# A change to a kernel

A Trainium2 kernel in raw Bass. Each change is traced through the code before it is run; then its result is given, and at the end why.

## The inputs

From the reference program:

~~~python
kernel_name = 'mk_gps_d1_gnn_r8_819f4f'
~~~

The reference program's inputs, by name, type and shape:

~~~text
x: float32 [6250, 256]
src: int32 [100000]
dst: int32 [100000]
L0_gnn_Wq: float32 [256, 256]
L0_gnn_Wk: float32 [256, 256]
L0_gnn_Wv: float32 [256, 256]
L0_gnn_Wo: float32 [256, 256]
L0_gnn_gamma: float32 [256]
L0_gnn_beta: float32 [256]
L0_mix_Wqkv: float32 [256, 768]
L0_mix_Wout: float32 [256, 256]
L0_mix_gamma: float32 [256]
L0_ffn_attention_mask: float32 [8, 1, 1, 512]
L0_ffn_wr: float32 [256, 1]
L0_ffn_br: float32 [1]
L0_ffn_w1: float32 [256, 1024]
L0_ffn_b1: float32 [1024]
L0_ffn_w2: float32 [1024, 256]
L0_ffn_b2: float32 [256]
~~~

## The kernel

This version passes the check below. Parts that the changes do not touch are left out, as marked.

~~~python
from contextlib import ExitStack
import numpy as np
import concourse.bass as bass
from concourse import mybir
F32 = mybir.dt.float32
I32 = mybir.dt.int32
ALU = mybir.AluOpType
ACT = mybir.ActivationFunctionType
AX = mybir.AxisListType.X
P = 128
N, D = 6250, 256
E = 100000
HEADS, DH = 8, 32
FF = 4 * D
NB = -(-N // P)
# ... lines 16 to 18 left out
GROUP = 16
STEPS = -(-(TILES + NB - 1) // GROUP) * GROUP
TURNS = STEPS // GROUP
SROWS = -(-STEPS // P)
CHUNKS = P // HEADS
CLEN = STEPS * P // CHUNKS
SCALE = float(DH) ** -0.5
# ... lines 26 to 29 left out
AW = D + HEADS
class Tally:
    def __init__(self, eng, sem):
        self.eng, self.sem, self.base, self.n, self.turn, self.per = eng, sem, 0, 0, None, 0
# ... lines 34 to 36 left out
    def inc(self, ins):
        ins.then_inc(self.sem, 1)
        self.n += 1
    def wait(self):
        self.eng.wait_ge(self.sem, self.now())
    def link(self, ins):
        self.inc(ins)
# ... lines 44 to 59 left out
def setup_phase(nc, m, a):
# ... lines 61 to 79 left out
    with ExitStack() as ctx:
        sem = lambda n: m.sem(n)
        PT = ctx.enter_context(nc.psum_tensor("PT", [P, 4, 512], F32))
        PC = ctx.enter_context(nc.psum_tensor("PC", [P, 512], F32))
        w_in, e_in, rows_in, end_set, end_in = (sem(n) for n in ("w_in", "e_in", "rows_in", "end_set", "end_in"))
        x_in = [sem(f"x_in{k}") for k in range(PARTS)]
        made, chain, counted, stat_var, stat_std = (sem(n) for n in (
            "const_made", "setup_chain", "counts_summed", "stat_var", "stat_std"))
# ... lines 88 to 236 left out
def projection_phase(nc, m, a):
    X = m.R1[:, 0:NB * D]
    QB = m.R2[:, 0:NB * D]
    XN = m.slots[:, 0:2 * D].rearrange("p (u c) -> p u c", u=2)
    XT = m.slots[:, 512:512 + 2 * D].rearrange("p (u k t) -> p u k t", u=2, k=2)
    KS = m.slots[:, 1024:1024 + 2 * D].rearrange("p (u c) -> p u c", u=2)
    MK = m.slots[:, 1536:1536 + 2 * D].rearrange("p (u c) -> p u c", u=2)
    TOP = m.slots[:, 2048:2048 + D]
    TOPT = m.slots[:, 2304:2306]
    DIAG = m.slots[:, 2560:2560 + D].rearrange("p (k c) -> p k c", k=2)
    last = NB // 2
    with ExitStack() as ctx:
        sem = lambda n: [m.sem(f"{n}{u}") for u in range(2)]
        PX = ctx.enter_context(nc.psum_tensor("PX", [P, 2, 512], F32))
        PP = ctx.enter_context(nc.psum_tensor("PP", [P, 2, 2, 512], F32))
# ... lines 252 to 259 left out
        def _(sp):
# ... lines 261 to 273 left out
            with sp.Fori(1, last) as i:
# ... lines 275 to 282 left out
        def _(act):
            def copy_x(i, u):
                act.wait_ge(turned[u], i + 1)
                act.wait_ge(x_free[u], i + 1)
                nc.scalar.activation(XT[:, u, :, :], PX[:, u, 0:D].rearrange("p (k t) -> p k t", k=2), ACT.Copy).then_inc(xt_made[u], 1)
            def copies(i, u, first=False):
                act.wait_ge(done[u], i + 1)
                nc.scalar.activation(QB[:, ds((i * 2 + u) * D, D)], PP[:, u, 0, 0:D], ACT.Copy).then_inc(copied[u], 1)
                if not first:
                    act.wait_ge(k_stored[u], i * 32)
                nc.scalar.activation(KS[:, u, :], PP[:, u, 0, D:2 * D], ACT.Copy).then_inc(copied[u], 1)
                if not first:
                    act.wait_ge(maxed[u], i + 0)
                nc.scalar.activation(MK[:, u, :], PP[:, u, 1, 0:D], ACT.Copy).then_inc(copied[u], 1)
# ... lines 297 to 306 left out
            with act.Fori(1, last) as i:
# ... lines 308 to 319 left out
        def _(pe):
            def turn(i, u):
                pe.wait_ge(xn_made[u], i + 1)
                for k in range(2):
                    ins = nc.tensor.transpose(PX[:, u, k * P:(k + 1) * P], XN[:, u, k * P:(k + 1) * P], m.ident[:, :])
                ins.then_inc(turned[u], 1)
            def project(i, u, first=False):
# ... lines 327 to 329 left out
                for c, n in ((0, 512), (1, 256)):
                    for k in range(2):
                        ins = nc.tensor.matmul(PP[:, u, c, 0:n], XT[:, u, k, :], m.WP[:, k, c * 512:c * 512 + n],
                                               start=(k == 0), stop=(k == 1))
                ins.then_inc(done[u], 1)
# ... lines 335 to 339 left out
            with pe.Fori(1, last) as i:
# ... lines 341 to 346 left out
            for k in range(2):
                ins = nc.tensor.transpose(PX[:, 0, k * P:(k + 1) * P], TOP[:, k * P:(k + 1) * P], m.ident[:, :])
            ins.then_inc(top_turned, 1)
            pe.wait_ge(diag_made, 2)
            for k in range(2):
                ins = nc.tensor.matmul(PX[:, 1, k * P:(k + 1) * P], m.ones[:, :], DIAG[:, k, :], start=True, stop=True)
            ins.then_inc(spread, 1)
        @block.vector
        def _(dve):
# ... lines 356 to 372 left out
            with dve.Fori(0, last - 1) as i:
# ... lines 374 to 388 left out
def score_phase(nc, m, a):
# ... lines 390 to 395 left out
    OH = take(16 * P).rearrange("p (h j e) -> p h j e", h=2, j=8)
# ... lines 397 to 399 left out
    XT = take(D).rearrange("p (k t) -> p k t", k=2)
    MK = take(D)
    VQ = take(2 * D)
    MV = take(2 * P + 2).rearrange("p (k w) -> p k w", k=2)
    KX = take(D)
    QM = take(D)
    QR = take(2 * HEADS).rearrange("p (s h) -> p s h", s=2)
    SUM = take(2 * P + 2).rearrange("p (k w) -> p k w", k=2)
    SAME, RDEN = take(P), take(2)
    CTX, CTXT = (take(2 * P).rearrange("p (k c) -> p k c", k=2) for _ in range(2))
    MIX = NB
    with ExitStack() as ctx:
        sem = lambda n: m.sem(n)
        PQ = ctx.enter_context(nc.psum_tensor("PQ", [P, 4, 512], F32))
        PT = ctx.enter_context(nc.psum_tensor("PTS", [P, 512], F32))
        PM = ctx.enter_context(nc.psum_tensor("PMX", [P, 2, 512], F32))
        PC = ctx.enter_context(nc.psum_tensor("PCX", [P, 512], F32))
# ... lines 417 to 420 left out
        mulled, scored = sem("s_mulled"), sem("s_scored")
# ... lines 422 to 435 left out
        def _(sp):
# ... lines 437 to 460 left out
            with sp.Fori(0, MIX - 1) as i:
                turn(i, True, True)
            turn(MIX - 1, True, False)
            for i in range(MIX, TURNS - 1):
# ... lines 465 to 468 left out
        def _(pool):
            nc.gpsimd.memset(SAME, 0.0).then_inc(same, 1)
            for g in range(P // DH):
                pool.wait_ge(same, g + 1)
                nc.gpsimd.memset(SAME[g * DH:(g + 1) * DH, g * DH:(g + 1) * DH], 1.0).then_inc(same, 1)
            def gather(i, first):
                for h in range(2):
                    pool.wait_ge(idx_made[h], i + 1)
                    for j in range(8 * h, 8 * h + 8):
                        if j % 2 == 0 and not first:
                            pool.wait_ge(mulled, i * 8 + j // 2 - 7)
# ... lines 480 to 485 left out
            with pool.Fori(1, TURNS) as i:
                gather(i, False)
        @block.scalar
        def _(act):
            def store(i, h, first):
# ... lines 491 to 493 left out
                nc.scalar.activation(ST[:, h, :], PT[0:P // 2, h * P:(h + 1) * P], ACT.Copy).then_inc(copied[h], 1)
                act.wait_ge(copied[h], i + 1)
                act.dma_start(half_rows(m.score_d, i, h), ST[:, h, :]).then_inc(stored[h], 16)
            def mix(i, n, first):
# ... lines 498 to 503 left out
                nc.scalar.activation(VQ, PM[:, 0, :], ACT.Copy).then_inc(vq_made, 1)
                if not first:
                    act.wait_ge(ctx_out, i + 0)
                nc.scalar.activation(MV[:, :, 0:P], PM[:, 1, 0:D].rearrange("p (k c) -> p k c", k=2), ACT.Copy).then_inc(mv_made, 1)
# ... lines 508 to 514 left out
            with act.Fori(2, MIX - 1) as i:
# ... lines 516 to 519 left out
            with act.Fori(MIX - 1, TURNS) as i:
                store(i - 1, 1, False)
                store(i, 0, False)
            store(TURNS - 1, 1, False)
            for h in range(2):
                act.wait_ge(stored[h], 16 * TURNS)
        @block.tensor
        def _(pe):
# ... lines 528 to 535 left out
            def project(i, first):
# ... lines 537 to 540 left out
                for c, n in ((0, 512), (1, 256)):
                    for k in range(2):
                        ins = nc.tensor.matmul(PM[:, c, 0:n], XT[:, k, :], m.WP[:, k, 768 + c * 512:768 + c * 512 + n],
                                               start=(k == 0), stop=(k == 1))
                ins.then_inc(projected, 1)
            def context(i, n, first):
# ... lines 547 to 550 left out
                for k in range(2):
                    ins = nc.tensor.matmul(PC[:, k * (P + 1):(k + 1) * (P + 1)], KX[0:n, k * P:(k + 1) * P], MV[0:n, k, :],
                                           start=True, stop=True)
                ins.then_inc(ctx_out, 1)
            def expand(i, first, n):
                for j in range(GROUP):
# ... lines 557 to 562 left out
                    if j % 2 == 0 and (g >= 4 or not first):
                        pe.wait_ge(mulled, i * 8 + g - 3)
                    ins = nc.tensor.matmul(PQ[:, g % 4, (j % 2) * D:(j % 2 + 1) * D], OH[:, j // 8, j % 8, :],
                                           QB[:, ds(block_of[j % 8] * D, D)], start=True, stop=True)
                    if j % 2:
                        ins.then_inc(q_out[g % 4], 1)
# ... lines 569 to 575 left out
            with pe.Fori(2, MIX - 1) as i:
                expand(i, False, P)
            expand(MIX - 1, False, NLAST)
            with pe.Fori(MIX, TURNS) as i:
                expand(i, False, 0)
            turn(TURNS - 1, 1, False)
            pe.wait_ge(ctx_made, 2)
            for k in range(2):
                ins = nc.tensor.transpose(PM[:, 0, k * P:(k + 1) * P], CTX[:, k, :], m.ident[:, :])
            ins.then_inc(ctx_turned, 1)
            pe.wait_ge(ctxt_made, 1)
            for k in range(2):
                ins = nc.tensor.matmul(PM[:, 1, k * D:(k + 1) * D], CTXT[:, k, :], m.Wout[:, k, :], start=True, stop=True)
            ins.then_inc(m_made, 1)
        @block.vector
        def _(dve):
            t = Tally(dve, chain)
            head = lambda x: x.rearrange("p (h d) -> p h d", h=HEADS)
            over = lambda x: x.rearrange("p (h o) -> p h o", o=1).broadcast_to([P, HEADS, DH])
# ... lines 595 to 597 left out
            def index(i, h):
                nc.vector.tensor_copy(m.IDX[:, 8 * h:8 * h + 8], m.SRC[:, ds(i * GROUP + 8 * h, 8)]).then_inc(idx_made[h], 1)
            def multiply(i, g, first):
                dve.wait_ge(q_out[g % 4], i * 2 + g // 4 + 1)
                dve.wait_ge(k_in[2 * g], (i + 1) * 16)
                dve.wait_ge(k_in[2 * g + 1], (i + 1) * 16)
                if g >= 2 or not first:
                    dve.wait_ge(scored, i * 8 + g - 1)
                nc.vector.tensor_tensor(PR[:, g % 2, :], PQ[:, g % 4, :], KG[:, 2 * g:2 * g + 2, :].rearrange("p j c -> p (j c)"),
                                        ALU.mult).then_inc(mulled, 1)
            def add_up(i, g, first):
                dve.wait_ge(mulled, i * 8 + g + 1)
                if g % 4 == 0 and not first:
                    dve.wait_ge(turned[g // 4], i + 0)
                nc.vector.tensor_reduce(SC[:, g // 4, (g % 4) * 2 * HEADS:(g % 4 + 1) * 2 * HEADS],
                                        PR[:, g % 2, :].rearrange("p (n d) -> p n d", d=DH), AX, ALU.add).then_inc(scored, 1)
            def mix(i, g, first):
# ... lines 615 to 619 left out
                if g == 3:
                    dve.wait_ge(vq_made, i + 1)
                    t.link(nc.vector.tensor_reduce(QR[:, 0, :], head(VQ[:, D:2 * D]), AX, ALU.max))
                    if not first:
                        dve.wait_ge(qs_stored, i * 16)
                    nc.vector.tensor_tensor(head(QM), head(VQ[:, D:2 * D]), over(QR[:, 0, :]), ALU.subtract).then_inc(q_sub, 1)
                if g == 5:
                    dve.wait_ge(q_exp, i + 1)
                    t.link(nc.vector.tensor_reduce(QR[:, 1, :], head(QM), AX, ALU.add))
                    t.link(nc.vector.reciprocal(QR[:, 1, :], QR[:, 1, :]))
                    nc.vector.scalar_tensor_tensor(out=head(QM), in0=head(QM), scalar=SCALE, in1=over(QR[:, 1, :]),
# ... lines 631 to 636 left out
            def turn(i, first, last, block):
                for g in range(8):
                    multiply(i, g, first)
# ... lines 640 to 643 left out
                    if g == 4 and not last:
                        index(i + 1, 0)
# ... lines 646 to 650 left out
                if not last:
                    index(i + 1, 1)
            index(0, 0)
            index(0, 1)
# ... lines 655 to 658 left out
            with dve.Fori(1, MIX) as i:
# ... lines 660 to 662 left out
            for i in range(MIX, TURNS):
                turn(i, False, i == TURNS - 1, False)
# ... lines 665 to 668 left out
            dve.wait_ge(same, P // DH + 1)
# ... lines 670 to 676 left out
def softmax_phase(nc, m, a):
    S, KEY = m.R1[:, 0:CLEN], m.R1[:, CLEN:2 * CLEN]
# ... lines 679 to 681 left out
    MSK = m.slots[:, 1280:1280 + 2 * CHUNKS]
    TOP = m.slots[:, 1344:1346]
    with ExitStack() as ctx:
        sem = lambda n: m.sem(n)
        s_in, key_in, end_made, end_out, ends_in = (sem(n) for n in ("m_sin", "m_kin", "m_end", "m_eout", "m_ein"))
        chain, diff, exped, ex_out = (sem(n) for n in ("m_chain", "m_diff", "m_exp", "m_xout"))
        block = ctx.enter_context(nc.Block())
        @block.sync
        def _(sp):
            for h in range(HEADS):
                sp.dma_start(KEY[h * CHUNKS:(h + 1) * CHUNKS, :],
                             m.key_rows[:, :].rearrange("s e -> (s e)").rearrange("(c l) -> c l", c=CHUNKS)).then_inc(key_in, 16)
            sp.dma_start(S, m.score_d[:, :].rearrange("h (c l) -> (h c) l", c=CHUNKS)).then_inc(s_in, 16)
            sp.wait_ge(end_made, 2)
            sp.dma_start(m.end_d[:, :], END).then_inc(end_out, 16)
            sp.wait_ge(end_out, 16)
            for h in range(HEADS):
                sp.dma_start(ENDS[h * CHUNKS:(h + 1) * CHUNKS, :],
                             m.end_d[h * CHUNKS:(h + 1) * CHUNKS, :].rearrange("c k -> (c k)").rearrange("(o n) -> o n", o=1)
                             .broadcast_to([CHUNKS, 4 * CHUNKS])).then_inc(ends_in, 16)
            sp.wait_ge(exped, 1)
            sp.dma_start(m.ex_d[:, :].rearrange("h (c l) -> (h c) l", c=CHUNKS), S).then_inc(ex_out, 16)
            sp.wait_ge(ex_out, 16)
        @block.scalar
        def _(act):
            act.wait_ge(diff, 1)
            nc.scalar.activation(S, S, ACT.Exp, scale=SCALE).then_inc(exped, 1)
        @block.vector
        def _(dve):
            t = Tally(dve, chain)
            dve.wait_ge(key_in, 16 * HEADS)
            t.inc(nc.vector.memset(CUT[:, 0:1], -BIG))
            t.inc(nc.vector.memset(CUT[:, CLEN:CLEN + 1], -BIG))
            t.link(nc.vector.tensor_tensor(CUT[:, 1:CLEN], KEY[:, 1:CLEN], KEY[:, 0:CLEN - 1], ALU.not_equal))
            t.link(nc.vector.tensor_scalar(CUT[:, 1:CLEN], CUT[:, 1:CLEN], -BIG, None, ALU.mult))
            dve.wait_ge(s_in, 16)
            t.link(nc.vector.tensor_tensor_scan(M, CUT[:, 0:CLEN], S, -BIG, ALU.add, ALU.max))
            t.link(nc.vector.tensor_tensor_scan(M[:, ::-1], CUT[:, 1:CLEN + 1][:, ::-1], M[:, ::-1], -BIG, ALU.add, ALU.max))
            nc.vector.tensor_copy(END[:, 0:2], M[:, 0:CLEN:CLEN - 1]).then_inc(end_made, 1)
            nc.vector.tensor_copy(END[:, 2:4], KEY[:, 0:CLEN:CLEN - 1]).then_inc(end_made, 1)
            dve.wait_ge(ends_in, 16 * HEADS)
            ends = ENDS.rearrange("p (c v k) -> p c v k", v=2, k=2)
            msk = MSK.rearrange("p (c k) -> p c k", k=2)
            for e in range(2):
                t.link(nc.vector.tensor_scalar(msk, ends[:, :, 1, :], END[:, 2 + e:3 + e], -BIG, ALU.not_equal, ALU.mult))
                t.link(nc.vector.tensor_tensor(msk, msk, ends[:, :, 0, :], ALU.add))
                t.link(nc.vector.tensor_reduce(TOP[:, e:e + 1], MSK, AX, ALU.max))
            for e in range(2):
                t.link(nc.vector.tensor_scalar(CUT[:, 0:CLEN], KEY, END[:, 2 + e:3 + e], -BIG, ALU.not_equal, ALU.mult))
                t.link(nc.vector.scalar_tensor_tensor(out=M, in0=CUT[:, 0:CLEN], scalar=TOP[:, e:e + 1], in1=M,
                                                      op0=ALU.add, op1=ALU.max))
            nc.vector.tensor_tensor(S, S, M, ALU.subtract).then_inc(diff, 1)
def aggregate_phase(nc, m, a):
    ACC = m.R1
    VG = m.slots.rearrange("p (j c) -> p j c", j=GROUP)
    OH = m.R2[:, 0:16 * P].rearrange("p (h j e) -> p h j e", h=2, j=8)
    WV = m.R2[:, 2048:2048 + GROUP * AW].rearrange("p (j c) -> p j c", j=GROUP)
    XT = m.R2[0:P // 2, 6400:6400 + 2 * P].rearrange("p (h e) -> p h e", h=2)
    EX = m.R2[:, 6656:6656 + P].rearrange("p (h n) -> p h n", h=2)
    at = [6784]
    def take(n):
        at[0] += n
        return m.R2[:, at[0] - n:at[0]]
    QI, XI, Z, H, XB = (take(D) for _ in range(5))
    QT = take(D).rearrange("p (k t) -> p k t", k=2)
    BST, ST, SD = take(8)[:, 0:6], take(2), take(2)[:, 0:1]
    assert NB + 2 < TURNS
    with ExitStack() as ctx:
        sem = lambda n: m.sem(n)
        PA = ctx.enter_context(nc.psum_tensor("PACC", [P, 4, 512], F32))
        PT = ctx.enter_context(nc.psum_tensor("PTG", [P, 2, 512], F32))
        passed, passed_v = sem("g_passed"), sem("g_passed_v")
        x_in = [sem(f"g_xin{h}") for h in range(2)]
        turned = [sem(f"g_turned{h}") for h in range(2)]
        zeroed, mulled, hot, summed, added = (sem(n) for n in ("g_zero", "g_mulled", "g_hot", "g_summed", "g_added"))
        idx_made = [sem(f"g_idx{h}") for h in range(2)]
        v_in = [sem(f"g_v{j}") for j in range(GROUP)]
        w_made = [sem(f"g_w{h}") for h in range(2)]
        PZT = ctx.enter_context(nc.psum_tensor("PZT", [P, 512], F32))
        PZM = ctx.enter_context(nc.psum_tensor("PZM", [P, 512], F32))
# ... lines 762 to 768 stand in the diff
                for h in range(2):
# ... lines 770 to 776 stand in the diff
                            out=VG[:, j, :], out_offset=None, in_=m.v_d[:, :],
                            in_offset=bass.IndirectOffsetOnAxis(ap=m.IDX[:, j:j + 1], axis=0)).then_inc(v_in[j], 16)
            gather(0, True)
            with pool.Fori(1, TURNS) as i:
                gather(i, False)
        @block.sync
        def _(sp):
            def load(i, h):
                sp.dma_start(XT[:, h, :], half_rows(m.ex_d, i, h)).then_inc(x_in[h], 16)
            def loads(i):
                for h in range(2):
                    sp.wait_ge(turned[h], i + 1)
                    load(i + 1, h)
            def load_q(b):
                sp.dma_start(QI, m.qs_d[ds(b * P, P), :]).then_inc(q_in, 16)
            def store_z(b):
                sp.wait_ge(z_made, b + 1)
                sp.dma_start(m.z_d[ds(b * P, P), :], Z).then_inc(z_out, 16)
            load(0, 0)
            load(0, 1)
            load_q(0)
            sp.dma_start(XI, a.x[0:P, :]).then_inc(zx_in, 16)
            loads(0)
            sp.wait_ge(z_turned, 1)
            load_q(1)
            with sp.Fori(1, NB - 1) as i:
                loads(i)
                sp.wait_ge(z_turned, i + 1)
                load_q(i + 1)
                store_z(i - 1)
                sp.dma_start(XI, a.x[ds(i * P, P), :]).then_inc(zx_in, 16)
            loads(NB - 1)
            store_z(NB - 2)
            sp.dma_start(XI[0:NLAST, :], a.x[(NB - 1) * P:N, :]).then_inc(zx_in, 16)
            loads(NB)
            store_z(NB - 1)
            with sp.Fori(NB + 1, TURNS - 1) as i:
                loads(i)
            sp.wait_ge(z_out, 16 * NB)
        @block.scalar
        def _(act):
# ... lines 818 to 828 stand in the diff
            def copy_q(b):
                act.wait_ge(z_turned, b + 1)
                nc.scalar.activation(QT, PZT[:, 0:D].rearrange("p (k t) -> p k t", k=2), ACT.Copy).then_inc(z_copied, 1)
# ... lines 832 to 848 stand in the diff
                pe.wait_ge(x_in[h], (i + 1) * 16)
                if not first:
                    pe.wait_ge(w_made[h], i * 2)
                pe.sem_inc(passed, 1)
                nc.tensor.transpose(PT[:, h, 0:P // 2], XT[:, h, :], m.ident[0:P // 2, 0:P // 2]).then_inc(turned[h], 1)
            def turn_q(b, first):
                pe.wait_ge(q_in, (b + 1) * 16)
                if not first:
                    pe.wait_ge(z_copied, b + 0)
                for k in range(2):
                    ins = nc.tensor.transpose(PZT[:, k * P:(k + 1) * P], QI[:, k * P:(k + 1) * P], m.ident[:, :])
                ins.then_inc(z_turned, 1)
            def mix(b, first):
                pe.wait_ge(z_copied, b + 1)
                if not first:
                    pe.wait_ge(z_taken, b + 0)
                for k in range(2):
                    ins = nc.tensor.matmul(PZM[:, 0:D], QT[:, k, :], m.Wmix[:, k, :], start=(k == 0), stop=(k == 1))
                ins.then_inc(z_mixed, 1)
            def sums(i, first, last, z):
                for j in range(GROUP):
                    if z and j == 3:
                        turn_q(i, first)
                    if z and j == 12:
                        mix(i, first)
                    if j % 8 == 0:
                        pe.wait_ge(hot, i * 2 + j // 8 + 1)
                        pe.wait_ge(w_made[j // 8], i * 2 + 2)
# ... lines 877 to 883 stand in the diff
                                     start=True, stop=True).then_inc(summed, 1)
                if not last:
                    turn(i + 1, 1, False)
            turn(0, 0, True)
            turn(0, 1, True)
            sums(0, True, False, True)
            with pe.Fori(1, NB) as i:
                sums(i, False, False, True)
            with pe.Fori(NB, TURNS - 1) as i:
                sums(i, False, False, False)
            sums(TURNS - 1, False, True, False)
        @block.vector
        def _(dve):
            t = Tally(dve, chain)
            def z_stats(b):
                dve.wait_ge(z_mixed, b + 1)
                t.link(nc.vector.bn_stats(BST, PZM[:, 0:D]))
                dve.sem_inc(passed_v, 1)
                nc.vector.bn_aggr(ST, BST).then_inc(z_var, 1)
            def z_finish(b, first):
                dve.wait_ge(z_std, b + 1)
                dve.wait_ge(z_var, b + 1)
                t.link(nc.vector.reciprocal(SD, SD))
                nc.vector.scalar_tensor_tensor(out=H, in0=PZM[:, 0:D], scalar=ST[:, 0:1], in1=m.rows[:, 2, :],
                                               op0=ALU.subtract, op1=ALU.mult).then_inc(z_taken, 1)
                dve.wait_ge(zx_in, (b + 1) * 16)
                t.link(nc.vector.tensor_tensor(XB, XI, m.rows[:, 1, :], ALU.add))
                dve.wait_ge(z_taken, b + 1)
                if not first:
                    dve.wait_ge(z_out, b * 16)
                nc.vector.scalar_tensor_tensor(out=Z, in0=H, scalar=SD, in1=XB,
                                               op0=ALU.mult, op1=ALU.add).then_inc(z_made, 1)
            def index(i, h):
                nc.vector.tensor_copy(m.IDX[:, 8 * h:8 * h + 8], m.SRC[:, ds(i * GROUP + 8 * h, 8)]).then_inc(idx_made[h], 1)
            def hots(i, h):
                nc.vector.tensor_tensor(OH[:, h, :, :], m.iota_row[:, :].rearrange("p (o n) -> p o n", o=1).broadcast_to([P, 8, P]),
                                        m.REL[:, ds(i * GROUP + 8 * h, 8)].rearrange("p (j o) -> p j o", o=1).broadcast_to([P, 8, P]),
                                        ALU.is_equal).then_inc(hot, 1)
            def multiply(i, g):
                dve.wait_ge(v_in[2 * g], (i + 1) * 16)
                dve.wait_ge(v_in[2 * g + 1], (i + 1) * 16)
                if g % 4 == 0:
                    dve.wait_ge(w_made[g // 4], i * 2 + 2)
                nc.vector.tensor_tensor(
                    WV[:, 2 * g:2 * g + 2, 0:D].rearrange("p j (h d) -> p j h d", d=DH),
                    VG[:, 2 * g:2 * g + 2, :].rearrange("p j (h d) -> p j h d", d=DH),
                    EX[:, g // 4, (g % 4) * 2 * HEADS:(g % 4 + 1) * 2 * HEADS].rearrange("p (j h o) -> p j h o", j=2, o=1)
                    .broadcast_to([P, 2, HEADS, DH]), ALU.mult).then_inc(mulled, 1)
            def add(i, j, b, first):
                dve.wait_ge(summed, i * GROUP + j + 1)
                if j or not first:
                    dve.wait_ge(added, i * GROUP + j)
                nc.vector.tensor_tensor(ACC[:, ds(b * AW, AW)], ACC[:, ds(b * AW, AW)], PA[:, j % 4, 0:AW],
                                        ALU.add).then_inc(added, 1)
            def turn(i, first, last, z):
# ... lines 939 to 945 stand in the diff
                        z_finish(i - 1, z == 1)
                    if g % 4 == 1:
                        block_of = blocks_of(nc, m, mybir.EngineType.DVE, i, g // 4)
                    if g:
                        add(i, 2 * g - 2, block_of[(2 * g - 2) % 8], first)
                        add(i, 2 * g - 1, block_of[(2 * g - 1) % 8], first)
                    if g == 4 and not last:
                        index(i + 1, 0)
                        hots(i + 1, 0)
                if not last:
                    index(i + 1, 1)
                add(i, GROUP - 2, block_of[6], False)
                add(i, GROUP - 1, block_of[7], False)
            nc.vector.memset(ACC[:, 0:NB * AW], 0.0).then_inc(zeroed, 1)
            dve.wait_ge(zeroed, 1)
            index(0, 0)
            index(0, 1)
            hots(0, 0)
            turn(0, True, False, 0)
            turn(1, False, False, 1)
            with dve.Fori(2, NB + 1) as i:
                t.enter(i - 2, 3)
                turn(i, False, False, 2)
                t.leave(NB - 1)
            with dve.Fori(NB + 1, TURNS - 1) as i:
                turn(i, False, False, 0)
            turn(TURNS - 1, False, True, 0)
def output_phase(nc, m, a):
    ACC = m.R1
    XT = m.R2[:, 0:2 * NB * P].rearrange("p (k t) -> p k t", k=2)
    SL = m.slots
    XI = SL[:, 0:2 * D].rearrange("p (u c) -> p u c", u=2)
    NI = SL[:, 512:512 + 2 * D].rearrange("p (u c) -> p u c", u=2)
    AI = SL[:, 1024:1024 + 4 * D].rearrange("p (u c) -> p u c", u=2)
    AT = SL[:, 2048:2048 + 4 * D].rearrange("p (u k t) -> p u k t", u=2, k=4)
    Y = m.EX[:, 0:2 * D].rearrange("p (u c) -> p u c", u=2)
    G = m.EX[:, 512:512 + 2 * D].rearrange("p (u c) -> p u c", u=2)
    H = m.EX[:, 1024:1024 + 2 * D].rearrange("p (u c) -> p u c", u=2)
    X1 = m.EX[:, 1536:1536 + 2 * D].rearrange("p (u c) -> p u c", u=2)
    X2 = m.EX[:, 2048:2048 + 2 * D].rearrange("p (u c) -> p u c", u=2)
    JUNK = m.EX[:, 2560:2560 + D]
    DEN = m.EX[:, 2816:2816 + 2 * HEADS].rearrange("p (u h) -> p u h", u=2)
    BST = m.EX[:, 2880:2880 + 36].rearrange("p (u k c) -> p u k c", u=2, k=3)
    ST = m.EX[:, 2944:2944 + 12].rearrange("p (u k c) -> p u k c", u=2, k=3)
    SD = m.EX[:, 2976:2976 + 8].rearrange("p (u k) -> p u k", u=2)
    with ExitStack() as ctx:
        sem = lambda n: [m.sem(f"{n}{u}") for u in range(2)]
        PT = ctx.enter_context(nc.psum_tensor("POT", [P, 2, 512], F32))
        PO = ctx.enter_context(nc.psum_tensor("POO", [P, 2, 512], F32))
        PX = ctx.enter_context(nc.psum_tensor("POX", [P, 2, 512], F32))
        x_in, at_made, turned, at_copied, o_made = (sem(n) for n in ("o_xin", "o_at", "o_turned", "o_copied", "o_made"))
        n_in, q_in = sem("o_nin"), sem("o_qin")
        var1, std1, var2, std2 = (sem(n) for n in ("o_var1", "o_std1", "o_var2", "o_std2"))
        x2_made, x2_turned, x2_copied = (sem(n) for n in ("o_x2", "o_x2t", "o_x2c"))
        chain, passed = m.sem("o_chain"), m.sem("o_passed")
        block = ctx.enter_context(nc.Block())
        last = NB // 2
        rows = lambda i, u: ds((i * 2 + u) * P, P)
        @block.sync
        def _(sp):
            def load(i, u, n):
                sp.dma_start(NI[:, u, :], m.xn_d[rows(i, u), :]).then_inc(n_in[u], 16)
                sp.dma_start(AI[:, u, D:2 * D], m.qs_d[rows(i, u), :]).then_inc(q_in[u], 16)
                sp.dma_start(XI[0:n, u, :], a.x[ds((i * 2 + u) * P, n), :]).then_inc(x_in[u], 16)
            load(0, 0, P)
            load(0, 1, P)
            with sp.Fori(0, last - 1) as i:
                for u in range(2):
                    sp.wait_ge(x2_made[u], i + 1)
                    load(i + 1, u, P)
            sp.wait_ge(x2_made[0], last)
            load(last, 0, NLAST)
        @block.scalar
        def _(act):
            def copy_a(i, u):
                act.wait_ge(turned[u], i + 1)
                nc.scalar.activation(AT[:, u, :, :], PT[:, u, :].rearrange("p (k t) -> p k t", k=4), ACT.Copy).then_inc(at_copied[u], 1)
            def root(i, u):
                act.wait_ge(var1[u], i + 1)
                nc.scalar.activation(SD[:, u, 0:2], ST[:, u, 0:2, 1], ACT.Sqrt, bias=m.eps[:, :]).then_inc(std1[u], 1)
            def root2(i, u):
                act.wait_ge(var2[u], i + 1)
                nc.scalar.activation(SD[:, u, 2:3], ST[:, u, 2, 1:2], ACT.Sqrt, bias=m.eps[:, :]).then_inc(std2[u], 1)
            def copy_x(i, u):
                act.wait_ge(x2_turned[u], i + 1)
                nc.scalar.activation(XT[:, :, ds((i * 2 + u) * P, P)], PX[:, u, 0:D].rearrange("p (k t) -> p k t", k=2),
                                     ACT.Copy).then_inc(x2_copied[u], 1)
            copy_a(0, 0)
            with act.Fori(0, last) as i:
                root(i, 0)
                copy_a(i, 1)
                root2(i, 0)
                copy_x(i, 0)
                root(i, 1)
                copy_a(i + 1, 0)
                root2(i, 1)
                copy_x(i, 1)
            root(last, 0)
            root2(last, 0)
            copy_x(last, 0)
        @block.tensor
        def _(pe):
            def attend(i, u, first):
                pe.wait_ge(at_made[u], i + 1)
                pe.wait_ge(q_in[u], (i + 1) * 16)
                for k in range(4):
                    ins = nc.tensor.transpose(PT[:, u, k * P:(k + 1) * P], AI[:, u, k * P:(k + 1) * P], m.ident[:, :])
                ins.then_inc(turned[u], 1)
                pe.wait_ge(at_copied[u], i + 1)
                for w, c in ((m.Wo, 0), (m.Wmix, 1)):
                    for k in range(2):
                        ins = nc.tensor.matmul(PO[:, u, c * D:(c + 1) * D], AT[:, u, 2 * c + k, :], w[:, k, :],
                                               start=(k == 0), stop=(k == 1))
                ins.then_inc(o_made[u], 1)
            def turn_x(i, u, first):
# ... lines 1061 to 1063 left out
                for k in range(2):
                    ins = nc.tensor.transpose(PX[:, u, k * P:(k + 1) * P], X2[:, u, k * P:(k + 1) * P], m.ident[:, :])
                ins.then_inc(x2_turned[u], 1)
# ... lines 1067 to 1071 left out
            with pe.Fori(1, last) as i:
# ... lines 1073 to 1078 left out
        def _(dve):
            t = Tally(dve, chain)
            def attention(i, u):
# ... lines 1082 to 1084 left out
                t.link(nc.vector.tensor_scalar(DEN[:, u, :], ACC[:, ds(b * AW + D, HEADS)], 1e-9, None, ALU.add))
                t.link(nc.vector.reciprocal(DEN[:, u, :], DEN[:, u, :]))
                nc.vector.tensor_tensor(AI[:, u, 0:D].rearrange("p (h d) -> p h d", d=DH),
                                        ACC[:, ds(b * AW, D)].rearrange("p (h d) -> p h d", d=DH),
                                        DEN[:, u, :].rearrange("p (h o) -> p h o", o=1).broadcast_to([P, HEADS, DH]),
# ... lines 1090 to 1116 left out
            def router(i, u):
# ... lines 1118 to 1127 left out
                t.link(nc.vector.tensor_tensor_reduce(out=JUNK, in0=X2[:, u, :], in1=m.rows[:, 4, :], scale=1.0, scalar=0.0,
# ... lines 1129 to 1138 left out
            with dve.Fori(1, last) as i:
# ... lines 1140 to 1150 left out
def feed_forward_phase(nc, m, a):
    BASE = m.R1
    XT = m.R2[:, 0:2 * NB * P].rearrange("p (k t) -> p k t", k=2)
    W1 = m.slots[:, 0:2 * FF].rearrange("p (k n) -> p k n", k=2)
    W2 = m.slots[:, 2 * FF:4 * FF].rearrange("p (c n) -> p c n", c=8)
    HT = m.EX[:, 0:8 * 512].rearrange("p (c t) -> p c t", c=8)
    TMP = m.EX[:, 4096:4096 + 4 * D].rearrange("p (u c) -> p u c", u=4)
    S = [m.EX[:, 5120 + 64 * k:5120 + 64 * k + NB] for k in range(10)]
    HI, LO, NEG, SGN, KEY, T1, T2, SEL, TIE, COEF = S
    C = m.EX[:, 5824:5856]
    U32 = mybir.dt.uint32
    groups = NB // 4
    with ExitStack() as ctx:
        sem = lambda n: m.sem(n)
        PH = ctx.enter_context(nc.psum_tensor("PFH", [P, 3, 512], F32))
        PY = ctx.enter_context(nc.psum_tensor("PFY", [P, 4, 512], F32))
        PS = ctx.enter_context(nc.psum_tensor("PFS", [P, 512], F32))
        w_in, chain, counted, total, ties, ranked = (sem(n) for n in ("f_win", "f_chain", "f_cnt", "f_tot", "f_ties", "f_rank"))
# ... lines 1169 to 1171 left out
        def _(sp):
            sp.dma_start(W1, a.L0_ffn_w1.rearrange("(k p) n -> p k n", p=P)).then_inc(w_in, 16)
            sp.dma_start(W2, a.L0_ffn_w2.rearrange("(c p) n -> p c n", p=P)).then_inc(w_in, 16)
            with sp.Fori(0, NB - 1) as b:
# ... lines 1176 to 1181 left out
        def _(act):
# ... lines 1183 to 1186 left out
            with act.Fori(0, groups) as i:
# ... lines 1188 to 1192 left out
        def _(pe):
            with pe.Fori(0, 32) as r:
# ... lines 1195 to 1201 left out
            def group(i, blocks, first):
                n = blocks * P
                for c in range(8):
                    if c >= 3 or not first:
                        pe.wait_ge(h_act, i * 8 + c - 2)
                    for k in range(2):
                        ins = nc.tensor.matmul(PH[:, c % 3, 0:n], W1[:, k, c * P:(c + 1) * P], XT[:, k, ds(i * 4 * P, n)],
                                               start=(k == 0), stop=(k == 1))
                    ins.then_inc(h_made, 1)
                pe.wait_ge(h_act, i * 8 + 8)
                for b in range(blocks):
                    if not first:
                        pe.wait_ge(tmp_made, i * 4 + b - 3)
                    for c in range(8):
                        ins = nc.tensor.matmul(PY[:, b, 0:D], HT[:, c, b * P:(b + 1) * P], W2[:, c, :],
                                               start=(c == 0), stop=(c == 7))
                    ins.then_inc(y_made, 1)
            group(0, 4, True)
            with pe.Fori(1, groups) as i:
# ... lines 1221 to 1223 left out
        def _(dve):
# ... lines 1225 to 1242 left out
            def search(key, base):
                t.link(nc.vector.memset(C[:, 0:1], 0.0))
                t.link(nc.vector.memset(C[:, 1:2], 32768.0))
                with dve.Fori(0, 16) as r:
# ... lines 1247 to 1287 left out
            with dve.Fori(1, groups) as i:
# ... lines 1289 to 1293 left out
def build_program(nc, a):
    m = Mem()
    with ExitStack() as ctx:
# ... lines 1297 to 1300 left out
        m.EX = sb("edge_values", [P, STEPS * HEADS])
# ... lines 1302 to 1306 left out
        m.IDX = sb("index", [P, GROUP], I32)
# ... lines 1308 to 1320 left out
        m.score_d, m.ex_d = dram("scores", [HEADS, STEPS * P]), dram("weights", [HEADS, STEPS * P])
        m.end_d = dram("piece_ends", [P, 4])
        for phase in (setup_phase, projection_phase, score_phase, softmax_phase,
                      aggregate_phase, output_phase, feed_forward_phase)[:PHASES]:
            used = []
            m.sem = lambda name: used.append(nc.alloc_semaphore(name)) or used[-1]
# ... lines 1327 to 1346 left out
~~~

## The check

Each version is built for the chip and then run in the instruction-level simulator with its race detector on. The run must end, and the outputs must be finite and agree with the reference within bounds. A version can fail by a data race, a semaphore race, a deadlock, NaN or inf, wrong values, a read of memory that it has not written, or a refusal by the build. The simulator fills memory that was never written with NaN and refuses most reads of bytes that still belong to an earlier tile. The race detector takes semaphore waits and drains, with what follows from them, as order. Queue order serves between TensorE's matmuls and transposes, except in the row-tile case below; on another engine it does not order a compute instruction's write after an earlier compute instruction's read, whatever the distance. It also counts as data races, when nothing orders them, two engines on one PSUM bank and 32-partition quadrant, reads included; two matmuls from different row tiles of one tiling mode into one bank and quadrant; and two Pool instructions in which different Q7 cores both read or both write the same 16 partitions, the cores being counted from each operand's start partition. A wait on an engine's compute instruction covers its earlier compute instructions. Most reads of SBUF or PSUM bytes last written under another tensor's name are refused, padding included.

## Change 1, to the kernel above

~~~diff
--- before.py
+++ after.py
@@ -762,7 +762,13 @@
         q_in, zx_in, z_turned, z_copied, z_mixed, z_taken = (sem(n) for n in (
             "z_qin", "z_xin", "z_turned", "z_copied", "z_mixed", "z_taken"))
         z_var, z_std, z_made, z_out, chain = (sem(n) for n in ("z_var", "z_std", "z_made", "z_out", "z_chain"))
+        mulled_act = sem("g_mulled_act")
         block = ctx.enter_context(nc.Block())
+        def wait_mulled(eng, i, pair):
+            if pair % 4 == 3:
+                eng.wait_ge(mulled_act, i * 2 + (pair // 4 + 1))
+            else:
+                eng.wait_ge(mulled, i * 6 + ((pair // 4) * 3 + pair % 4 + 1))
         @block.gpsimd
         def _(pool):
             def gather(i, first):
@@ -770,7 +776,7 @@
                     pool.wait_ge(idx_made[h], i + 1)
                     for j in range(8 * h, 8 * h + 8):
                         if j % 2 == 0 and not first:
-                            pool.wait_ge(mulled, i * 8 + j // 2 - 7)
+                            wait_mulled(pool, i - 1, j // 2)
                         if j % 2 == 0:
                             pool.sem_inc(passed, 1)
                         nc.gpsimd.indirect_dma_start(
@@ -818,11 +824,21 @@
             def weights(i, h, first):
                 act.wait_ge(turned[h], i + 1)
                 if not first:
-                    act.wait_ge(mulled, i * 8 + 4 * h - 4)
+                    wait_mulled(act, i - 1, 4 * h + 2)
                     act.wait_ge(summed, i * GROUP + 8 * h - 8)
                 nc.scalar.activation(EX[:, h, :], PT[:, h, 0:P // 2], ACT.Copy).then_inc(w_made[h], 1)
                 nc.scalar.activation(WV[:, 8 * h:8 * h + 8, D:AW], PT[:, h, 0:P // 2].rearrange("p (j h) -> p j h", j=8),
                                      ACT.Copy).then_inc(w_made[h], 1)
+            def multiply(i, h):
+                pair = 4 * h + 3
+                for j in (2 * pair, 2 * pair + 1):
+                    act.wait_ge(v_in[j], (i + 1) * 16)
+                act.wait_ge(w_made[h], i * 2 + 2)
+                for j in (2 * pair, 2 * pair + 1):
+                    for head in range(HEADS):
+                        ins = nc.scalar.activation(WV[:, j, head * DH:(head + 1) * DH], VG[:, j, head * DH:(head + 1) * DH], ACT.Copy,
+                                                   scale=EX[:, h, (j % 8) * HEADS + head:(j % 8) * HEADS + head + 1])
+                ins.then_inc(mulled_act, 1)
             def root(b):
                 act.wait_ge(z_var, b + 1)
                 nc.scalar.activation(SD, ST[:, 1:2], ACT.Sqrt, bias=m.eps[:, :]).then_inc(z_std, 1)
@@ -832,17 +848,22 @@
             weights(0, 0, True)
             weights(0, 1, True)
             copy_q(0)
-            weights(1, 0, False)
-            weights(1, 1, False)
+            for h in range(2):
+                multiply(0, h)
+                weights(1, h, False)
             with act.Fori(1, NB) as i:
                 root(i - 1)
                 copy_q(i)
-                weights(i + 1, 0, False)
-                weights(i + 1, 1, False)
+                for h in range(2):
+                    multiply(i, h)
+                    weights(i + 1, h, False)
             root(NB - 1)
-            with act.Fori(NB + 1, TURNS) as i:
-                weights(i, 0, False)
-                weights(i, 1, False)
+            with act.Fori(NB, TURNS - 1) as i:
+                for h in range(2):
+                    multiply(i, h)
+                    weights(i + 1, h, False)
+            multiply(TURNS - 1, 0)
+            multiply(TURNS - 1, 1)
         @block.tensor
         def _(pe):
             def turn(i, h, first):
@@ -877,7 +898,7 @@
                     if j == 8 and not last:
                         turn(i + 1, 0, False)
                     if j % 2 == 0:
-                        pe.wait_ge(mulled, i * 8 + j // 2 + 1)
+                        wait_mulled(pe, i, j // 2)
                     if j >= 4 or not first:
                         pe.wait_ge(added, i * GROUP + j - 3)
                     nc.tensor.matmul(PA[:, j % 4, 0:AW], OH[:, j // 8, j % 8, :], WV[:, j, :],
@@ -939,7 +960,8 @@
                 for g in range(8):
                     if g == 0:
                         hots(i, 1)
-                    multiply(i, g)
+                    if g % 4 < 3:
+                        multiply(i, g)
                     if z and g == 1:
                         z_stats(i - 1)
                     if z and g == 4:
~~~

### Trace

1. The hunks in order.
 - Hunk 1 adds the semaphore `mulled_act` and `wait_mulled`, which splits the eight pair counts per turn into 6 on `mulled` and 2 on `mulled_act`.
 - Hunk 2 moves Pool's wait before it refills `VG` slots.
 - Hunk 3 moves ACT's wait before it rewrites `EX`, and adds an ACT `multiply` for pairs 3 and 7 (`WV`, `VG`, `EX`, `v_in[6]`, `[7]`, `[14]`, `[15]`, `w_made`).
 - Hunk 4 reorders ACT: `multiply(i, h)` then `weights(i + 1, h)`.
 - Hunk 5 moves PE's wait before its `WV` matmuls.
 - Hunk 6 stops DVE from running `multiply(i, 3)` and `multiply(i, 7)`, together with their waits.

2. Counts in `wait_mulled`. DVE multiplies at g = 0,1,2,4,5,6, so `mulled` rises by 6 a turn.
 - Turn 0: pair 0 needs 1, pair 2 needs 3, pair 4 needs 0+3+0+1 = 4, pair 6 needs 6. These match the order of increments.
 - `mulled_act`: pair 3 needs i*2+1 and pair 7 needs i*2+2, against one increment per ACT `multiply`. Turn 5: pair 7 needs 12, which is the 12th increment.
 - The counts agree.

3. Pool refill. For gather(1), j = 6, `wait_mulled(pool, 0, 3)` waits for `mulled_act` >= 1, which is ACT's `multiply(0, 0)`. That increment sits on the last of 16 activations and covers the earlier ones. Slots 6 and 7 are then free. Slots 14 and 15 wait for 2. No `VG` slot is refilled too early.

4. ACT operands. `ACT.Copy` with `scale=EX[:, h, ...]` takes a `[128,1]` operand. The Trainium skill's ScalarE page allows a per-partition pointer operand for scale, and all operands are fp32 in SBUF. Column `(j % 8) * HEADS + head` for j = 6, head 0 is 48, the same column that the DVE form read for g = 3 ((3%4)*16 = 48). Before reading `EX`, `multiply` waits for `w_made[h]` >= i*2+2, so both writes of `weights(i, h)` have completed. Legal, and the values match.

5. Does ACT rewrite `EX` while its own `multiply` may still be reading it? `weights(i+1, h)` waits for pair 4h+2 on `mulled`, and queue order on ACT does not serve. It also has `act.wait_ge(summed, i * GROUP + 8 * h - 8)`. For weights(1,0) that is `summed` >= 8, so matmul j = 7 of turn 0 has completed. At j = 6 PE passed `wait_mulled(pe, 0, 3)`, that is `mulled_act` >= 1. The chain from ACT multiply to PE matmul to ACT wait orders the write after the read. The `summed` line closes this.

6. `WV` rewritten by ACT. `multiply(1, 0)` writes WV[6..7]. Their previous readers are matmuls 6 and 7 of turn 0, and `weights(1, 0)`, earlier on ACT, waited for `summed` >= 8. For h = 1 `weights(1, 1)` waited for 16. Ordered.

7. Is there a cycle? ACT trip i runs root(i-1), copy_q(i), multiply(i,0), weights(i+1,0), multiply(i,1), weights(i+1,1).
 - root(i-1) needs `z_stats(i - 1)`, at DVE turn i, g = 1. That needs only DVE pairs 0 and 1, plus mix(i-1), which is already behind.
 - copy_q(i) needs `turn_q(i)` at PE j = 3, for which pairs 0 and 1 suffice.
 - multiply(i,0) needs v_in[6..7]. Pool issues those gathers once `idx_made[0]` reaches i+1 (turn i-1, g = 4) and the previous pair 3 is done.
 - weights(i+1,0) needs `turned[0]` >= i+2, from PE at j = 8. PE passes j = 6 once `multiply(i, 0)` is done. It reaches j = 8 with `w_made[1]` >= 2i+2 from the previous trip. No cycle so far.
 - multiply(i,1) and weights(i+1,1) follow in the same way.
 - Last turn: the loop ends at i = TURNS-2 with weights(TURNS-1, h), and two tail multiplies follow. `mulled_act` ends at 2*TURNS.
 - No deadlock found.

8. Waits that left DVE with hunk 6: v_in[6], v_in[7] at g = 3 and v_in[14], v_in[15] at g = 7. Did anything else on DVE lean on them? DVE rewrites the gather offsets: `nc.vector.tensor_copy(m.IDX[:, 8 * h:8 * h + 8], ...)`. Gather j reads `m.IDX[:, j:j + 1]`, and its completion raises `v_in[j]`.

9. First half: `index(i + 1, 0)` at g = 4 writes IDX[0:8]. Just before it, in the same g, stand add(i,6) and add(i,7). The second waits for `summed` >= i*16+8. Matmul 7 follows `mulled_act` >= 2i+1, and ACT got there after v_in[6] and v_in[7] reached (i+1)*16. Those gathers are finished, so the removed wait is replaced indirectly. Columns 0 to 5 are covered by DVE's own waits at g = 0 to 2. Ordered.

10. Second half: `index(i + 1, 1)` writes IDX[8:16], after the g loop and before `add(i, GROUP - 2, ...)`. Turn 0 on DVE:
 - g = 4, 5, 6 wait for v_in[8] through v_in[13] >= 16.
 - g = 7 now multiplies nothing; it runs add(0,12) and add(0,13), with `summed` >= 13 and 14.
 - Matmuls 12 and 13 rest on pair 6, that is `mulled` >= 6, and not on `mulled_act` >= 2.
 - Then `index(1, 1)` overwrites IDX[8:16].
 Gathers 14 and 15 of turn 0 read columns 14 and 15. Their completion is seen by ACT in `multiply(0, 1)`, whose result DVE meets only through `summed` >= 15, in add(0,14), one line after the write.

11. Might another wait supply the order? v_in[13] >= 16 says gather 13 landed. Gather 14 is a later Pool instruction on its own semaphore. The Trainium skill's DMA page says nothing orders DMAs across the engines; the ordering available is the completion semaphore. `passed` is only incremented on Pool; no printed line of DVE waits for it. `z_std`, waited on by z_finish at g = 4, comes from root(i-1), ahead of multiply(i,1) on ACT. `added` is DVE's own semaphore. `idx_made[1]` runs the other way. Nothing orders DVE's write after those two reads.

12. The same gap repeats each turn. In a middle turn i = 10, gather 14 also waits for `mulled_act` >= 20, already met. Whether it was issued in time depends on timing alone. If gather 14 were late, it would fetch rows of the next turn and the values would be wrong; on any schedule the two accesses are unordered.

13. Weighing. Counts, operands, the rewriting of `EX` and `WV`, and progress all close. One fault remains: dropping DVE's waits for v_in[14] and v_in[15] leaves `index(i + 1, 1)` unordered against the reads of IDX columns 14 and 15 by gathers 14 and 15. It exists from turn 0 on every schedule, so the race detector should report it before any value comparison. The forecast is a data race on the index buffer.

Verdict before the run: it fails with a data race (chance of passing: 4 in 100).

### Result

The version failed with a data race.

~~~text
RaceCondition: Single-core race (core 0)
WRITE(index) without proper synchronization with prior op READ(index) that updates g_v14 to 16, but this WRITE only waited on g_v14 >= 0 since its last clear or decrement (832 increments before that are not counted).
Prior Instruction I-2720 :  PL DMACopy out=[dt.float32@slots_set+3584:[[4096, 128], [1, 256]]] in=[dt.float32@v_rows_set:[[256, 6272], [1, 256]], dt.int32@index_set+14:[[16, 128], [1, 1]], R[Pool_last_index_2718]] queue=qPoolDynamic mode=Copy oob_is_err=True cce_op=AluOpType.bypass single_packet=False ant_dge_precooked=False  update:S[g_v14]+=16
Current Instruction I-3703 : DVE TensorCopy out=[dt.int32@index_set+8:[[16, 128], [1, 8]]] in=[dt.int32@source_set+24:[[832, 128], [1, 8]]]  update:S[g_idx1]++1
~~~

## Trying a fix

Step 10 found it: `g_v14` is `v_in[14]`, I-2720 reads `index_set+14`, and I-3703 copies `source_set+24` to `index_set+8`, hence `index(1, 1)` of turn 0. The repair must restore DVE's `v_in[14]` and `v_in[15]` waits there; columns 6 and 7 stay covered.

~~~diff
--- before.py
+++ after.py
@@ -976,4 +976,6 @@
                         hots(i + 1, 0)
                 if not last:
+                    dve.wait_ge(v_in[14], (i + 1) * 16)
+                    dve.wait_ge(v_in[15], (i + 1) * 16)
                     index(i + 1, 1)
                 add(i, GROUP - 2, block_of[6], False)
~~~

Both waits stand before the copy, so gathers 14 and 15 of turn i have finished reading their offsets. Their next increments follow `idx_made[1]`, raised by that copy, so no semaphore race arises. Those gathers need only the previous turn's `mulled_act` and `idx_made[1]`, so no cycle forms. A fault hidden behind the first, such as one in ACT's new multiplies, remains possible, but steps 5 to 7 close those paths. Chance of passing: 90 in 100.

The patched version passed the check.

The run confirms that the two waits cure the fault and that the rest of the change passes beside them; nothing was run on a chip. The forecast's "need only" is too narrow: Pool first waits for `idx_made[0]` and `mulled` too, still without a cycle. Against the passing kernel no freedom is given up: there too DVE waited for both gathers, in `multiply(i, 7)`, before this copy. Moving `index(i + 1, 1)` below the last `add` would also order it, through `summed` and `mulled_act`, so the try's "must restore" is too strong; that form was not run.

## Why change 1 failed

The deciding rule comes from the Trainium skill's DMA page: a DMA's completion semaphore is the order available, so a write to a gather's offsets needs that completion behind it, for example by a wait of its own engine or through a chain of waits. In the passing kernel the waits inside DVE's `multiply(i, 7)` gave it.

A chip could be harmed too, since no printed line stops DVE writing before gather 14 has read its offsets, and it would then fetch the next turn's rows; not run.

The trace in hindsight. The forecast was right, by the right cause. Step 10 decided it.

Step 11 has one false clause: "`passed` is only incremented on Pool". PE's `turn` also runs `pe.sem_inc(passed, 1)`. No printed line waits on it, so the conclusion stands.

The runs agree with step 9: the message names the second half, although `index(1, 0)` comes earlier in DVE's program, and the patched version passes with no wait added for the first half. It also keeps the split counts and ACT's `multiply`, so steps 2 to 7 met no objection in the simulator. Two points rested on left-out lines: step 4's "all operands are fp32 in SBUF" on the declarations of `m.R2` and `m.slots`, of which the message shows only the slots buffer as float32, and step 11's "Nothing orders" on the body of `blocks_of`, where the message bears it out.

To carry over. When a share of work moves to another engine, list the waits that leave with it and check each later access, on the old engine or on one that waits for it, that relied on them. Here the gather-completion waits also protected the rewriting of the gathers' index columns.
